# A change to a kernel

A Trainium2 kernel in raw Bass. Each change is traced through the code before it is run; then its result is given, and at the end why.

## The inputs

The reference program's inputs, by name, type and shape:

~~~text
L0_attn_x: float32 [4, 1024, 256]
L0_attn_miu_x: float32 [1, 1, 256]
L0_attn_lam: float32 [5, 1, 1, 256]
L0_attn_A: float32 [256, 160]
L0_attn_Bp: float32 [5, 32, 256]
L0_attn_td_miu: float32 [1, 1, 256]
L0_attn_tdA: float32 [256, 64]
L0_attn_tdB: float32 [64, 256]
L0_attn_u: float32 [4, 64]
L0_attn_Wk: float32 [256, 256]
L0_attn_Wv: float32 [256, 256]
L0_attn_Wr: float32 [256, 256]
L0_attn_Wo: float32 [256, 256]
L0_attn_Wg1: float32 [256, 160]
L0_attn_Wg2: float32 [160, 256]
L0_attn_gamma: float32 [256]
L0_attn_beta: float32 [256]
L0_ffn_Wr: float32 [256, 8]
L0_ffn_br: float32 [8]
L0_ffn_W1: float32 [8, 256, 512]
L0_ffn_b1: float32 [8, 512]
L0_ffn_W2: float32 [8, 512, 256]
L0_ffn_b2: float32 [8, 256]
~~~

## The kernel

This version passes the check below. Parts that the changes do not touch are left out, as marked.

~~~python
from contextlib import ExitStack
import numpy as np
import concourse.bass as bass
from concourse import mybir
F32 = mybir.dt.float32
F32R = mybir.dt.float32r
I32 = mybir.dt.int32
U32 = mybir.dt.uint32
ALU = mybir.AluOpType
ACT = mybir.ActivationFunctionType
AX = mybir.AxisListType
P = 128
NB, T, C = 4, 1024, 256
TOK = NB * T
CC = C // P
HEAD = 64
H2 = P // HEAD
NT = TOK // P
NCH = T // P
HID, E = 512, 8
HC = HID // P
LORA, NS = 32, 5
GR = NS * LORA
TDR = 64
GROUPS = CC * H2
EPS_LN = 1e-5
EPS_GN = 1e-5 * GROUPS
LEAF = 64
LEVELS = [0, 1, 2, 4, 8, 16, 32]
# ... lines 30 to 39 stand in the diff
SPARE = 3 * P
# ... lines 41 to 54 stand in the diff
WIDE = LEAF + LEAF // 2
LSTEP = 512 // (CC * UB)
NGROW = 7
# ... lines 58 to 60 left out
SHIFT = [4 + (P * c - 4) % NS for c in range(NCH)]
BASE = [(P * c + NS - f) // NS for c, f in enumerate(SHIFT)]
GSEG = NS * SEG
TC5 = NS * GSEG
GAP = 172
PAD, TAIL = 4, 184
ROWS = NB * (T + 1) + PAD
# ... lines 68 to 72 left out
def other(u, c):
    return (1, c) if u == 0 else (0, c + 1)
def nth(u, c, n):
    return 5 * seq(u, c) + n + 1
def program(nc, io):
    with ExitStack() as ctx:
        def sb(name, shape, dt=F32):
            return ctx.enter_context(nc.sbuf_tensor(name, shape, dt))
        xnf = sb("xnT", [P, PAD + CC * ROWS + TAIL])
        w1 = sb("w1", [P, E * CC * HID])
        w2 = sb("w2", [P, E * HC * C])
        b1c = sb("b1c", [P, E * HC])
# ... lines 85 to 87 left out
        wk, wr, wv, wo = (sb(n, [P, CC, C]) for n in ("wk", "wr", "wv", "wo"))
        wg1 = sb("wg1", [P, CC, GR])
        wg2x = sb("wg2x", [P, C], F32R)
        wg2 = sb("wg2", [P, C])
# ... lines 92 to 98 stand in the diff
        place = sb("place", [P, 2, NT], I32)
        placef = sb("placef", [P, 2, NT])
        src_row = sb("src_row", [P, FT], I32)
        dst_row = sb("dst_row", [P, FT], I32)
# ... lines 103 to 109 stand in the diff
        ba = sb("ba", [P, CC, UB, P])
        RK = sb("RK", [P, 4 * COLS])
        R, K = (RK[:, 2 * COLS * k:2 * COLS * (k + 1)].rearrange("p (u c b n) -> p u c b n", u=2, c=CC, b=UB) for k in range(2))
# ... lines 113 to 125 left out
        res = sb("res", [P, 2, UB, C])
        rows = sb("rows", [P, 4, C])
        xs, ys = rows[:, 0:2, :], rows[:, 2:4, :]
# ... lines 129 to 134 stand in the diff
        G2 = ctx.enter_context(nc.psum_tensor("G2", [P, 1024], F32))
        F2 = ctx.enter_context(nc.psum_tensor("F2", [P, 1024], F32))
        YB = ctx.enter_context(nc.psum_tensor("YB", [P, 1024], F32))
        G = [G2[:, 0:512], G2[:, 512:1024]]
        FA, FB = F2[:, 0:512], F2[:, 512:1024]
# ... lines 140 to 144 left out
        cd_d = nc.dram_tensor("cd_d", [NCH * 2 * LORA, NSEG * P], F32, kind="Internal").ap()
        gd_d = nc.dram_tensor("gd_d", [2 * 2 * LORA, UN], F32, kind="Internal").ap()
        s = {n: ctx.enter_context(nc.semaphore("s_" + n)) for n in (
            "cv cn c1 c2 w x0 x1 x2 x3 x4 x5 x6 x7 xk ck0 ck1 ck2 z_pool omx bn ag ve rs nm xna xnd xnp tr tc sc ws lg xx hm h hi lo "
            "four hg hf hc cx ls lgc lgt bst cst wvc ew1 ew2 "
            "step exp cnt cnb bw slot att ohp inv back srow drow ex "
            "cr0 cr1 "
# ... lines 152 to 158 stand in the diff
        def flat(a):
            return a.rearrange("p b n -> p (b n)")
# ... lines 161 to 164 left out
        def bcast(a, n):
            return a.rearrange("p (g o) -> p g o", o=1).broadcast_to([a.shape[0], a.shape[1], n])
        xnT = xnf[:, PAD:PAD + CC * ROWS].rearrange("p (c n) -> p c n", c=CC)[:, :, 0:NB * (T + 1)].rearrange("p c (b t) -> p c b t", b=NB)
        ident = con[:, IDN:IDN + P]
# ... lines 169 to 172 left out
        rout = flat(rows)[:, 0:NROUTE]
# ... lines 174 to 176 left out
        xtok = w2[:, 0:NT * C].rearrange("p (n c) -> p n c", n=NT)
        xxb = [w1[:, CC * NSEG * SEG * k:CC * NSEG * SEG * (k + 1)].rearrange("p (c n) -> p c n", c=CC) for k in range(2)]
        FAT = 2 * CC * NSEG * SEG
        HAT = FAT + 2 * TC5
# ... lines 181 to 186 stand in the diff
        cnt = small[:, 64:64 + E]
        lgs = w1s[:, 0, :, :].rearrange("p k n -> p (k n)")[:, 0:NT * E]
        wA = flat(z)[:, 0:CC * GR].rearrange("p (c n) -> p c n", c=CC)
# ... lines 190 to 207 left out
        def tokens_of(c, cc, shift):
            at = PAD + cc * ROWS + BASE[c] + shift - 1
# ... lines 210 to 214 left out
        def first_strips():
            found = []
            for b in range(UB):
                at = [GSEG * (UB * s + b) + SHIFT[0] - (b - s) % NS for s in range(NS)]
# ... lines 219 to 231 left out
        def own_columns(c):
            at = FAT + TC5 * (c % 2) + SHIFT[c]
# ... lines 234 to 236 left out
        def kept(c, t):
            own = cd_d[2 * LORA * c:2 * LORA * (c + 1), NS * P * t:NS * P * (t + 1)]
# ... lines 239 to 245 left out
        def tiles_of(h):
            f = list(range(FIRST[h], FIRST[h] + EACH[h]))
            return f if EACH[h] == 3 else [None] + f if h == 1 else [None] + f
        def short(h):
            return h < NU - 2 and EACH[h] == 2
        def totals(u, B):
            at = 0 if B == 1 else sum(COLS // b for b in (1, 2, 4, 8, 16, 32, 64) if b < B)
# ... lines 253 to 260 left out
        def tensor_program(pe):
# ... lines 262 to 324 left out
            def totals_back():
                oh = flat(res[:, 0, :, :])[:, 256:512]
# ... lines 327 to 331 left out
            def counts():
                oh = flat(res[:, 0, :, :])[:, 256:512]
# ... lines 334 to 386 left out
            def decay_up(u, c):
# ... lines 388 to 390 left out
                for cc in range(CC):
                    for h in range(H2):
                        for b in range(UB):
                            rows, at = slice(TDR * b, TDR * (b + 1)), slice(HEAD * h, HEAD * (h + 1))
# ... lines 395 to 433 left out
            def first_levels(u, c):
# ... lines 435 to 440 left out
                for cc in range(CC):
                    for b in range(UB):
                        for k in range(P // LEAF):
                            at = slice(LEAF * k, LEAF * (k + 1))
# ... lines 445 to 496 left out
            def read_out(u, c, b):
# ... lines 498 to 509 left out
                for cc in range(CC):
                    at = b * C + cc * P
                    for k in range(P // LEAF):
                        own = slice(LEAF * k, LEAF * (k + 1))
                        pe.matmul(Y[own, at:at + P], R[:, u, cc, b, own], S[:, u, b * CC + cc, :], start=True, stop=False, tile_position=(0, LEAF * k))
                    for h in range(H2):
                        for k in range(P // LEAF):
                            own = slice(LEAF * k, LEAF * (k + 1))
# ... lines 518 to 546 left out
            def gated_back(u, c):
                pe.wait_ge(s["z"], seq(u, c) + 1)
                for b in range(UB):
                    for cc in range(CC):
                        i1 = pe.transpose(Y[:, b * C + cc * P:b * C + (cc + 1) * P], z[:, b, cc * P:(cc + 1) * P], ident)
                i1.then_inc(s["zt"])
# ... lines 553 to 558 left out
            number = {}
            def tokens(f):
                pe.wait_ge(s[f"xs{f % 2}"], 16 * (f // 2 + 1))
                if f == 0:
                    pe.wait_ge(s["ex"], 1)
                    pe.wait_ge(s["back"], 1)
                else:
                    pe.wait_ge(s["fh"], f)
# ... lines 567 to 588 stand in the diff
                fa, fb, fc = tiles_of(h)
                v = other(u, c)
# ... lines 591 to 596 left out
                else:
# ... lines 598 to 600 left out
                    hidden(fa)
                    decay_down(u, c + 1)
                    state(u, c)
# ... lines 604 to 609 stand in the diff
                first_levels(*v)
                if fa is not None:
                    down(fa)
# ... lines 613 to 624 left out
                if fc is not None:
                    tokens(fc)
                receptance(u, c + 1)
                if fc is not None:
# ... lines 629 to 634 stand in the diff
                if fc is not None:
                    down(fc)
# ... lines 637 to 733 left out
        def vector_program(dve):
# ... lines 735 to 759 left out
            def shifted_half(u):
                for cc in range(CC):
                    dve.wait_ge(s["sc"], CC * u + cc + 1)
                    for b in range(UB):
                        own = half_of(codes_in(0, cc), u)[:, :, b, :]
# ... lines 765 to 776 left out
            def logits():
                dve.wait_ge(s["lgt"], 1)
                dve.wait_ge(s["c1"], 48)
                dve.tensor_tensor(Lg, LL[:, :].rearrange("p (t e) -> p t e", e=LORA)[:, :, 0:E],
                                  brr[:, :].rearrange("p (o e) -> p o e", o=1).broadcast_to([P, NT, E]), ALU.add).then_inc(s["ls"])
            def weights():
                dve.wait_ge(s["c2"], 80)
                dve.tensor_copy(bst[:, :, :], braw).then_inc(s["bst"])
                dve.wait_ge(s["bst"], 1)
                at = slice(2 * LORA, 4 * LORA)
                dve.tensor_tensor(bst[at, :, :], braw[at, :, :], bst[at, :, :].bitcast(F32), ALU.subtract).then_inc(s["bst"])
            def centred():
# ... lines 789 to 791 left out
                dve.tensor_reduce(mwv, wv3, AX.X, ALU.add).then_inc(s["cst"])
                dve.wait_ge(s["cst"], 1)
                dve.tensor_scalar(mwv, mwv, 1.0 / HEAD, None, ALU.mult).then_inc(s["cst"])
# ... lines 795 to 797 left out
                at = slice(2 * LORA, 4 * LORA)
                dve.tensor_tensor(wg2x[at, :], raw[at, :], wg2x[at, :].bitcast(F32), ALU.subtract).then_inc(s["gx"])
                dve.wait_ge(s["cst"], 2)
                dve.tensor_tensor(wv3, wv3, bcast(mwv, HEAD), ALU.subtract).then_inc(s["wvc"])
            def area(n):
                return flat(res[:, n // 2, :, :])[:, 256 * (n % 2):256 * (n % 2) + 256].rearrange("p (t e) -> p t e", e=E)
# ... lines 804 to 810 stand in the diff
                dve.wait_ge(s["step"], n)
            def less_maximum():
                dve.wait_ge(s["ls"], 1)
                step(1, dve.tensor_reduce(m1, Lg, AX.X, ALU.max))
                dve.tensor_tensor(ex, Lg, bcast(m1, E), ALU.subtract).then_inc(s["step"])
            def probabilities():
                dve.wait_ge(s["exp"], 1)
                step(3, dve.tensor_reduce(m1, ex, AX.X, ALU.add))
                dve.reciprocal(m1, m1).then_inc(s["step"])
            def largest():
                dve.wait_ge(s["step"], 4)
                dve.tensor_tensor(ex, ex, bcast(m1, E), ALU.mult).then_inc(s["ve"])
                dve.wait_ge(s["ve"], NJ + 1)
                dve.tensor_reduce(prob[:, :], ex, AX.X, ALU.max).then_inc(s["ve"])
                dve.wait_ge(s["ve"], NJ + 2)
                dve.tensor_tensor(oh, ex, bcast(prob[:, :], E), ALU.is_equal).then_inc(s["ve"])
                dve.wait_ge(s["ve"], NJ + 3)
                dve.wait_ge(s["c2"], 80)
                dve.tensor_tensor(oh, oh, rank8, ALU.mult).then_inc(s["ve"])
                dve.wait_ge(s["ve"], NJ + 4)
                dve.tensor_reduce(m1, oh, AX.X, ALU.max).then_inc(s["ve"])
# ... lines 832 to 850 stand in the diff
                dve.tensor_scalar(place[:, 0, :], slot[:, :], 7, None, ALU.logical_shift_right).then_inc(s["slot"])
                dve.tensor_scalar(place[:, 1, :], slot[:, :], P - 1, None, ALU.bitwise_and).then_inc(s["slot"])
                dve.wait_ge(s["slot"], 3)
                dve.tensor_copy(placef[:, :, :], place[:, :, :]).then_inc(s["slot"])
# ... lines 855 to 861 stand in the diff
                dve.tensor_tensor(at_tile[:, :, FT:2 * FT], to, bcast(prob[:, :], FT), ALU.mult).then_inc(s["att"])
                dve.wait_ge(s["att"], 2)
                dve.tensor_tensor(to, to, bcast(rout[:, ROW:ROW + NT], FT), ALU.mult).then_inc(s["att"])
            def at_rows(g):
                iota = rout[:, IOTA:IOTA + P].rearrange("p (o n) -> p o n", o=1).broadcast_to([P, 8, P])
                dve.tensor_tensor(at_row[:, 8 * g:8 * g + 8, :], iota, bcast(placef[:, 1, 8 * g:8 * g + 8], P), ALU.is_equal).then_inc(s["ohp"])
            def table():
                dve.wait_ge(s["inv"], 4)
                dve.tensor_copy(of_row[:, :, :], FA[:, 0:2 * FT].rearrange("p (x f) -> p f x", x=2)).then_inc(s["back"])
            def rows_of_tiles():
                dve.wait_ge(s["back"], 1)
                dve.tensor_copy(src_row[:, :], of_row[:, :, 0]).then_inc(s["srow"])
                dve.scalar_tensor_tensor(spare[:, :], of_row[:, :, 0], 0.0, con[:, SPARE:SPARE + 1].broadcast_to([P, FT]), ALU.is_equal, ALU.mult).then_inc(s["drow"])
# ... lines 875 to 886 stand in the diff
                dve.wait_ge(s["mm"], nth(u, c, n))
                dve.wait_ge(s["ba"], q + 1)
# ... lines 889 to 907 left out
            def added(u, c, n):
                dve.wait_ge(s["m"], nth(u, c, n))
                buf = mixture(u, c, n)
                dve.tensor_tensor(buf, buf, xunit(u, c, 1), ALU.add).then_inc(s["x"])
            def key(u, c):
# ... lines 913 to 917 left out
                dve.scalar_tensor_tensor(flat4(K[:, u]), D[:, u, 0:COLS], 1.0, bank(u, c, "k")[:, :], ALU.min, ALU.mult).then_inc(s["k"])
            def level(u, c, li):
                q = seq(u, c)
                dve.wait_ge(s["lev"], NVISIT * q + (1 if li < 2 else 2 if li < 5 else 3))
                if li == 5:
                    dve.wait_ge(s["big"], q + 1)
                if li:
                    dve.wait_ge(s["a"], NLEV * q + li)
                elif q:
# ... lines 927 to 933 stand in the diff
                    n = LEAF // (2 * B)
# ... lines 935 to 941 stand in the diff
                i = (1, 2, 4, 8, 16, 32, 64).index(B)
                if B == 1:
# ... lines 944 to 947 left out
                if B in SAVED:
                    dve.wait_ge(s["sv"], NSAVE * q + SAVED.index(B) + 1)
# ... lines 950 to 961 left out
                dve.tensor_tensor(totals(u, 2 * B), tt[:, :, 0], tt[:, :, 1], ALU.mult).then_inc(s["gr"])
# ... lines 963 to 985 left out
            def variance(u, c):
                q = seq(u, c)
                dve.wait_ge(s["sq"], q + 1)
                dve.tensor_reduce(gv, heads(squared(u, c)), AX.X, ALU.add).then_inc(s["va"])
                dve.wait_ge(s["va"], q + 1)
                dve.tensor_scalar(gv, gv, 1.0 / HEAD, EPS_GN, ALU.mult, ALU.add).then_inc(s["gv"])
            def normed(u, c):
# ... lines 993 to 996 left out
                dve.tensor_tensor(heads(flat(yn)), heads(Y[:, :]), bcast(gy, HEAD), ALU.mult).then_inc(s["yg"])
            def affine(u, c):
                q = seq(u, c)
                dve.wait_ge(s["yg"], q + 1)
                dve.tensor_tensor(yn[:, :, :], yn[:, :, :], gab[:, 0:1, :].broadcast_to([P, UB, C]), ALU.mult).then_inc(s["ym"])
                dve.wait_ge(s["ym"], q + 1)
                dve.tensor_tensor(yn[:, :, :], yn[:, :, :], gab[:, 1:2, :].broadcast_to([P, UB, C]), ALU.add).then_inc(s["yb"])
            def gated(u, c):
                q = seq(u, c)
                dve.wait_ge(s["gg"], q + 1)
                dve.wait_ge(s["yb"], q + 1)
                dve.tensor_tensor(flat(z), flat(yn), BB[:, :], ALU.mult).then_inc(s["z"])
# ... lines 1009 to 1014 stand in the diff
                if f > 1:
                    dve.wait_ge(s[f"ys{f % 2}"], 16 * (f // 2))
                dve.scalar_tensor_tensor(ys[:, f % 2, :], FB[:, 0:C], of_row[:, f, 1:2], b2t[:, f % 2, :], ALU.mult, ALU.add).then_inc(s["fy"])
            def half(h):
                u, c = h % 2, h // 2
                fa, fb, fc = tiles_of(h)
                v = other(u, c)
                mixed(u, c + 1, 0)
                added(u, c + 1, 0)
# ... lines 1024 to 1029 stand in the diff
                add_state(u, c)
                grow(*v, 1)
                levels(*v, 0)
                if fa is not None:
# ... lines 1034 to 1046 left out
                if fb is not None:
                    expert_out(fb)
                levels(*v, 2, 3, 4)
# ... lines 1050 to 1055 stand in the diff
                    expert_out(fc)
            dve.wait_ge(s["z_pool"], 1)
            dve.wait_ge(s["cv"], 16)
            dve.tensor_scalar(omx, vec[:, MX:MX + CC], -1.0, 1.0, ALU.mult, ALU.add).then_inc(s["omx"])
# ... lines 1060 to 1191 left out
        def scalar_program(act):
# ... lines 1193 to 1256 left out
            def exponentials():
                ex = flat(res[:, 0, :, :])[:, 0:256]
# ... lines 1259 to 1318 left out
            def block(u, c):
                q = seq(u, c)
                act.wait_ge(s["lev"], NVISIT * (q + 1))
                if q > 1:
                    act.wait_ge(s["y"], q - 1)
                act.activation(AT[0:LEAF, u, :, :, :, LEAF:P].rearrange("p h c b n -> p (h c b) n"), pairs[0:LEAF, :, 0:LEAF], ACT.Copy).then_inc(s["big"])
            def spread(u, c):
                act.wait_ge(s["a"], NLEV * (seq(u, c) + 1))
                for k in range(P // LEAF):
                    at = slice(LEAF * k, LEAF * (k + 1))
# ... lines 1329 to 1331 left out
            def key_back(u, c):
# ... lines 1333 to 1336 left out
                act.activation(flat(Kt), BB[:, :], ACT.Copy).then_inc(s["kt"])
            def squares(u, c):
                q = seq(u, c)
                act.wait_ge(s["y"], q + 1)
                if 0 < q < NU - 1:
                    act.wait_ge(s["om"], q)
                act.activation(squared(u, c), Y[:, :], ACT.Square).then_inc(s["sq"])
            def gated_back(u, c):
                act.wait_ge(s["zt"], seq(u, c) + 1)
                act.activation(flat(zT), Y[:, :], ACT.Copy).then_inc(s["zc"])
            def out(u, c):
                q = seq(u, c)
                act.wait_ge(s["om"], q + 1)
                if c:
# ... lines 1351 to 1357 stand in the diff
            def first_bias():
                act.wait_ge(s["ex"], 1)
                e = act.value_load(expert[0:1, 0:1], min_val=0, max_val=E - 1)
                act.dma_start(b2t[:, 0, :], io["b2"][bass.ds(e * C, C)].partition_broadcast(P)).then_inc(s["b20"], 16)
            number = {}
            def tokens(f):
                act.wait_ge(s["fxt"], f + 1)
# ... lines 1365 to 1385 stand in the diff
                fa, fb, fc = tiles_of(h)
                v = other(u, c)
# ... lines 1388 to 1392 left out
                else:
                    tokens(fa)
# ... lines 1395 to 1410 stand in the diff
                saved(*v, 4)
# ... lines 1412 to 1418 stand in the diff
                saved(*v, 32)
# ... lines 1420 to 1436 stand in the diff
            act.dma_start(con[:, :], io["con"]).then_inc(s["cn"], 16)
            for dst, src in ((wrt, io["Wr"].rearrange("(c p) n -> p c n", p=P)),
                             (wA, io["A"].rearrange("(c p) n -> p c n", p=P)), (brr[:, :], io["br"].partition_broadcast(P))):
# ... lines 1440 to 1511 left out
            tokens(LAST[0])
            last_bias(LAST[0])
            saved(1, c, 2)
# ... lines 1515 to 1521 stand in the diff
            saved(1, c, 32)
            rectified(LAST[1])
# ... lines 1524 to 1530 stand in the diff
            out(0, c)
            rectified(LAST[2])
            gated_back(1, c)
            out(1, c)
        def gpsimd_program(pool):
            def inverse_deviation(j):
                rs = moments_of(j)[2]
                pool.wait_ge(s["ve"], j + 1)
                pool.tensor_tensor(rs, rs, mhalf[:, 0:1].broadcast_to([P, 4]), ALU.pow).then_inc(s["rs"])
            def normalise(j):
                st, mv, rs, nm = moments_of(j)
                pool.wait_ge(s["rs"], j + 1)
                pool.tensor_scalar(xtok[:, 4 * j + 3, :], xall[:, 4 * j + 3, :], mv[:, 3, 0:1], rs[:, 3:4], ALU.subtract, ALU.mult).then_inc(s["xnp"])
# ... lines 1544 to 1579 left out
            def half(h):
                u, c = h % 2, h // 2
                fa, fb, fc = tiles_of(h)
# ... lines 1583 to 1631 left out
        def sync_program(sp):
# ... lines 1633 to 1647 left out
            def keep_gate(u, c):
                sp.wait_ge(s["th"], seq(u, c) + 1)
                sp.wait_ge(s["tx"], seq(u, c) + 1)
                if c:
                    sp.wait_ge(s[f"gr{u}"], GRN * c)
                own = gd_d[2 * LORA * u:2 * LORA * (u + 1), :]
                for t in range(4):
                    sp.dma_start(own[:, QT * t:QT * (t + 1)].rearrange("(x r) n -> r x n", x=2), ghl[LORA * t:LORA * (t + 1), u, :, :]).then_inc(s[f"gd{u}"], 16)
            def gate(u, c):
                sp.wait_ge(s[f"gd{u}"], GDN * (c + 1))
                if c:
                    sp.wait_ge(s["gg"], seq(u, c) - 1)
                for k in range(2):
                    sp.dma_start(tgx[2 * LORA * k:2 * LORA * (k + 1), u, :].bitcast(F32), gd_d[2 * LORA * u:2 * LORA * (u + 1), :]).then_inc(s[f"gr{u}"], 16)
            def out_is_x(k):
                if k < NCH:
                    at = slice(NB * P * k, NB * P * (k + 1))
                    sp.dma_start(io["out"][at, :], io["x"][at, :]).then_inc(s["out"], 16)
                else:
                    sp.dma_start(io["out"][TOK:TOK + P, :], io["x"][0:P, :]).then_inc(s["out"], 16)
# ... lines 1668 to 1684 stand in the diff
            for q in range(4):
                sp.dma_start(braw[LORA * q:LORA * (q + 1), :, :], io["Bp"].rearrange("s r c -> r s c")).then_inc(s["c2"], 16)
            sp.dma_start(rout, io["rout"]).then_inc(s["c2"], 16)
            for dst, src in (
                    (tdA[:, :, :], io["tdA"].rearrange("(c p) n -> p c n", p=P)), *((tdB[TDR * b:TDR * (b + 1), :], io["tdB"]) for b in range(UB)),
                    (wk[:, :, :], io["WkT"].rearrange("(c p) n -> p c n", p=P)),
                    (wv[:, :, :], io["WvT"].rearrange("(c p) n -> p c n", p=P)),
                    (wr[:, :, :], io["WrT"].rearrange("(c p) n -> p c n", p=P)),
                    (wg1[:, :, :], io["Wg1"].rearrange("(c p) n -> p c n", p=P)),
# ... lines 1694 to 1700 stand in the diff
            for j in range(NJ):
                sp.wait_ge(s["xna"], j + 1)
                sp.wait_ge(s["xnd"], j + 1)
                sp.wait_ge(s["xnp"], j + 1)
                sp.dma_start(xkr[j, :, :, :], xtok[:, 4 * j:4 * j + 4, :]).then_inc(s["xk"], 16)
# ... lines 1706 to 1708 left out
            sp.wait_ge(s["ck0"], CSN)
# ... lines 1710 to 1714 left out
            sp.wait_ge(s["ck1"], CSN)
# ... lines 1716 to 1726 left out
            gate(1, 0)
            codes(1, 1)
# ... lines 1729 to 1742 stand in the diff
            gate(1, NCH - 1)
            for f in LAST[1:]:
                bias(f)
            sp.wait_ge(s["out"], 16 * (NCH + 1))
            sp.wait_ge(s["st0"], 16 * NCH)
            sp.wait_ge(s["st1"], 16 * NCH)
            for u in range(2):
                sp.wait_ge(s[f"ys{u}"], 16 * ((FT + 1 - u) // 2))
# ... lines 1751 to 1755 left out
def constants():
    con = np.zeros((P, NCONST), np.float32)
    con[:, IDN:IDN + P] = np.eye(P)
    a = np.arange(P)
    rout = np.zeros((P, NROUTE), np.float32)
# ... lines 1761 to 1777 stand in the diff
    return con, rout, msk, before
def kernel(**inp):
# ... lines 1780 to 1782 left out
    con, rout, msk, before = constants()
# ... lines 1784 to 1786 left out
    arrays = {
        "x": g["a_x"].reshape(TOK, C), "con": con, "rout": rout, "msk": msk, "before": before, "vec": vec,
        "gamma": g["a_gamma"].reshape(C), "beta": g["a_beta"].reshape(C),
# ... lines 1790 to 1796 stand in the diff
    io = {k: nc.dram_tensor(f"in_{k}", v.shape, mybir.dt.from_np(v.dtype), kind="ExternalInput").ap()
          for k, v in arrays.items()}
    io["out"] = nc.dram_tensor("out", (TOK + P, C), F32, kind="ExternalOutput").ap()
# ... lines 1800 to 1802 left out
~~~

## The check

Each version is built for the chip and then run in the instruction-level simulator with its race detector on. The run must end, and the outputs must be finite and agree with the reference within bounds. A version can fail by a data race, a semaphore race, a deadlock, NaN or inf, wrong values, a read of memory that it has not written, or a refusal by the build. The simulator fills memory that was never written with NaN and refuses most reads of bytes that still belong to an earlier tile.

## Change 1, to the kernel above

~~~diff
--- before.py
+++ after.py
@@ -30,10 +30,25 @@
 UB = NB // 2
 UN = UB * P
 NU = 2 * NCH
-FT = (TOK + E * (P - 1)) // P
-EACH = [0 if h == 0 else 2 if h % 6 == 1 else 3 for h in range(NU - 2)]
+QR = P // 4
+FULL = -(-(TOK - E * (P - 1)) // P)
+QUADS = -(-((TOK - FULL * P + E * (QR - 1)) // QR) // 4)
+FT = FULL + QUADS
+NENTRY = FULL + 4 * QUADS
+EACH = [0 if h == 0 else 3 if 2 <= h <= 6 else 2 for h in range(NU - 2)]
 FIRST = [sum(EACH[:h]) for h in range(NU - 1)]
 LAST = list(range(FIRST[-1], FT))
+QUAD = [FIRST[h] for h in range(2, 7)] + [FIRST[h] + 1 for h in range(8, 12)]
+assert len(QUAD) == QUADS and len(LAST) == 3
+def quads_to(f):
+    return sum(q < f for q in QUAD)
+def fulls_to(f):
+    return f - quads_to(f)
+def entry(f):
+    return FULL + 4 * quads_to(f) if f in QUAD else fulls_to(f)
+FULLS = [f for f in range(FT) if f not in QUAD]
+def bias_landed(f):
+    return sum(64 if n in QUAD else 16 for n in range(f % 2, f + 1, 2))
 MX, TDM, UU, LAM = [CC * n for n in range(4)]
 NVEC = LAM + CC * NS
 IDN, TRI, ONE = 0, P, 2 * P
@@ -41,14 +56,14 @@
 LOW = SPARE + 1
 NCONST = LOW + 1
 RANK8 = 0
-TILE_AT = RANK8 + E * NT
-TILE_NO = TILE_AT + E * NT
-IOTA = TILE_NO + FT * (E - 1)
-ROW = IOTA + P
+IOTA = RANK8 + E * NT
+TILE_ID = IOTA + P
+ROW = TILE_ID + FT
 NROUTE = ROW + NT
 COLS = CC * UN
 CHUNK_TOT = sum(COLS // B for B in (1, 2, 4, 8, 16, 32, 64))
 NLEV = len(LEVELS)
+NMASK = LEAF + (NLEV - 1) * (LEAF // 2)
 NVISIT = 3
 NSAVE = 4
 SAVED = (2, 4, 16, 32)
@@ -92,7 +107,7 @@
         vec = sb("vec", [P, NVEC])
         gab = sb("gab", [P, 2, C])
         con = sb("con", [P, NCONST])
-        msk = sb("msk", [P, len(LEVELS), LEAF], U32)
+        msk = sb("msk", [P, NMASK], U32)
         brr = sb("brr", [P, E])
         S = sb("S", [P, 2, UB * CC, P])
         slot = sb("slot", [P, NT], I32)
@@ -103,7 +118,8 @@
         spare = sb("spare", [P, FT])
         of_row = sb("of_row", [P, FT, 2])
         prob = sb("prob", [P, NT])
-        expert = sb("expert", [1, FT], I32)
+        expert = sb("expert", [1, NENTRY], I32)
+        whole = sb("whole", [P, E], I32)
         small = sb("small", [P, 96])
         cd = sb("cd", [P, 2, NS, UN])
         mix = sb("mix", [P, 3, CC, UB, P])
@@ -129,6 +145,7 @@
         xsT = sb("xsT", [P, CC, P])
         w1s = sb("w1s", [P, CC, HC, P])
         hsT = sb("hsT", [P, HC, P])
+        hq = sb("hq", [P, HID])
         b2t = sb("b2t", [P, 2, C])
         gn2 = sb("gn2", [P, 2, UB * GROUPS])
         gv, gy = (gn2[:, n, :] for n in range(2))
@@ -152,7 +169,7 @@
             "ba mm m x tA tw tB d km k vm v rm r gm tg th tx gx gd0 gd1 gr0 gr1 "
             "ru lev a gr sv big spread "
             "kT kt y sq S_dec sm S_new gg va gv gy yg ym yb z zt zc om o st0 st1 "
-            "xs0 xs1 b20 b21 bp fxt fx fw fhm fh fym fy ys0 ys1 "
+            "wf0 wf1 wq1 wq2 b1q fq fqt xs0 xs1 b20 b21 bp fxt fx fw fhm fh fym fy ys0 ys1 "
             "out").split()}
         def cvec(col, cc):
             return vec[:, col + cc:col + cc + 1]
@@ -181,6 +198,9 @@
         codes_f = [w1[:, FAT + TC5 * k:FAT + TC5 * (k + 1)] for k in range(2)]
         codes_hl = [w1[:, HAT + 2 * NS * P * k:HAT + 2 * NS * P * (k + 1)].rearrange("p (x i n) -> p x i n", x=2, i=NS) for k in range(3)]
         wAs = xxb[1].rearrange("p c n -> p (c n)")[:, 0:2 * CC * GR].rearrange("p (x c n) -> p x c n", x=2, c=CC)
+        first_of = [w1s, w1[:, 7 * CC * HID:8 * CC * HID].rearrange("p (c k n) -> p c k n", c=CC, k=HC)]
+        w1q = w1[:, 0:4 * CC * HID].rearrange("p (t c n) -> p t c n", t=4, c=CC)
+        w2q = w1[:, 4 * CC * HID:7 * CC * HID].rearrange("p (t k n) -> p t k n", t=3, k=HC)
         before = w1s[:, 1, 1, :]
         always = w1s[:, 1, 2, 0:E].rearrange("p (o e) -> p o e", o=1)
         totT = flat(res[:, 1, :, :])[:, 256:512]
@@ -567,22 +587,46 @@
                 for cc in range(CC):
                     i1 = pe.transpose(FA[:, cc * P:(cc + 1) * P], xs[:, f % 2, cc * P:(cc + 1) * P], ident)
                 i1.then_inc(s["fxt"])
-                number[f] = pe.value_load(expert[0:1, f:f + 1], min_val=0, max_val=E - 1)
+                number[f] = pe.value_load(expert[0:1, entry(f):entry(f) + 1], min_val=0, max_val=E - 1)
             def hidden(f):
                 pe.wait_ge(s["fx"], f + 1)
                 if f:
                     pe.wait_ge(s["fy"], f)
-                pe.wait_ge(s["fw"], f + 1)
-                for k in range(HC):
+                if f in QUAD:
+                    pe.wait_ge(s["wq1"], 64 * (quads_to(f) + 1))
                     for cc in range(CC):
-                        i1 = pe.matmul(FB[:, k * P:(k + 1) * P], w1s[:, cc, k, :], xsT[:, cc, :], start=(cc == 0), stop=(cc == 1))
+                        for t in range(4):
+                            at = slice(QR * t, QR * (t + 1))
+                            i1 = pe.matmul(FB[at, 0:HID], xsT[:, cc, at], w1q[:, t, cc, :],
+                                           start=(cc == 0), stop=(cc == 1), tile_position=(0, QR * t))
+                else:
+                    i = fulls_to(f)
+                    pe.wait_ge(s[f"wf{i % 2}"], 16 * (i // 2 + 1))
+                    for k in range(HC):
+                        for cc in range(CC):
+                            i1 = pe.matmul(FB[:, k * P:(k + 1) * P], first_of[i % 2][:, cc, k, :], xsT[:, cc, :], start=(cc == 0), stop=(cc == 1))
                 i1.then_inc(s["fhm"])
+            def turned(f):
+                if f in QUAD:
+                    pe.wait_ge(s["fq"], quads_to(f) + 1)
+                    for k in range(HC):
+                        i1 = pe.transpose(FB[:, k * P:(k + 1) * P], hq[:, k * P:(k + 1) * P], ident)
+                    i1.then_inc(s["fqt"])
             def down(f):
                 pe.wait_ge(s["fh"], f + 1)
                 if f == 0:
                     pe.wait_ge(s["ew2"], 128)
+                if f in QUAD:
+                    pe.wait_ge(s["wq2"], 48 * (quads_to(f) + 1))
                 for k in range(HC):
-                    i1 = pe.matmul(FB[:, 0:C], hsT[:, k, :], w2[:, bass.ds(number[f] * (HC * C) + k * C, C)], start=(k == 0), stop=(k == HC - 1))
+                    own = w2[:, bass.ds(number[f] * (HC * C) + k * C, C)]
+                    if f in QUAD:
+                        for t in range(4):
+                            at = slice(QR * t, QR * (t + 1))
+                            i1 = pe.matmul(FB[at, 0:C], hsT[:, k, at], w2q[:, t - 1, k, :] if t else own,
+                                           start=(k == 0), stop=(k == HC - 1), tile_position=(0, QR * t))
+                    else:
+                        i1 = pe.matmul(FB[:, 0:C], hsT[:, k, :], own, start=(k == 0), stop=(k == HC - 1))
                 i1.then_inc(s["fym"])
             def half(h):
                 u, c = h % 2, h // 2
@@ -604,6 +648,8 @@
                 mixed(u, c + 1, 2)
                 read_out(u, c, 0)
                 read_out(u, c, 1)
+                if fa is not None:
+                    turned(fa)
                 decay_up(u, c + 1)
                 if short(h):
                     state(u, c)
@@ -629,6 +675,7 @@
                     hidden(fc)
                 last_levels(*v)
                 gated_back(u, c)
+                turned(fc)
                 gate_down(u, c + 1)
                 if not short(h + 1):
                     output(u, c)
@@ -804,7 +851,11 @@
             ex, oh, pre = (area(n) for n in range(3))
             Lg = lgs.rearrange("p (t e) -> p t e", e=E)
             m1 = small[:, 0:NT]
-            tl, en = small[:, 32:40], small[:, 40:48]
+            flat_of = lgs[:, 0:4 * E]
+            fin, tl, fex, qn = (flat_of[:, E * n:E * (n + 1)] for n in range(4))
+            fboth = flat_of.rearrange("p (k e) -> p k e", e=E)[:, 0:3:2, :]
+            starts = flat_of[:, E:3 * E]
+            qin, c31 = small[:, 32:40], small[:, 40:48]
             rank8 = rout[:, RANK8:RANK8 + NT * E].rearrange("p (t e) -> p t e", e=E)
             def step(n, i1):
                 i1.then_inc(s["step"])
@@ -832,19 +883,32 @@
                 dve.wait_ge(s["ve"], NJ + 5)
                 dve.tensor_tensor(oh, rank8, bcast(m1, E), ALU.is_equal).then_inc(s["step"])
             def tiles_of_experts():
-                cmp = lgs.rearrange("p (e j) -> p e j", e=E)
-                tile_at = rout[:, TILE_AT:TILE_AT + E * NT].rearrange("p (e j) -> p e j", e=E)
                 dve.wait_ge(s["step"], 6)
-                step(7, dve.tensor_tensor(cmp, bcast(cnt, NT), tile_at, ALU.is_gt))
-                step(8, dve.tensor_reduce(tl, cmp, AX.X, ALU.add))
-                step(9, dve.tensor_tensor_scan(en, tl, tl, 0.0, ALU.add, ALU.bypass))
-                step(10, dve.tensor_tensor(tl, en, tl, ALU.subtract))
-                step(11, dve.tensor_scalar(tl, tl, float(P), None, ALU.mult))
+                dve.tensor_scalar(c31, cnt, float(QR - 1), None, ALU.add)
+                step(7, dve.tensor_copy(whole[:, :], cnt))
+                step(8, dve.tensor_scalar(whole[:, :], whole[:, :], 7, None, ALU.logical_shift_right))
+                step(9, dve.tensor_copy(tl, whole[:, :]))
+                step(10, dve.tensor_tensor_scan(fin, tl, tl, 0.0, ALU.add, ALU.bypass))
+                step(11, dve.tensor_tensor(fex, fin, tl, ALU.subtract))
+                step(12, dve.tensor_scalar(fboth, fboth, float(FULL), None, ALU.min))
+                step(13, dve.tensor_tensor(tl, fin, fex, ALU.subtract))
+                step(14, dve.scalar_tensor_tensor(whole[:, :], tl, -float(P), c31, ALU.mult, ALU.add))
+                step(15, dve.tensor_scalar(whole[:, :], whole[:, :], 5, None, ALU.logical_shift_right))
+                step(16, dve.tensor_copy(qn, whole[:, :]))
+                step(17, dve.tensor_tensor_scan(qin, qn, qn, 0.0, ALU.add, ALU.bypass))
+                step(18, dve.tensor_tensor(qn, qin, qn, ALU.subtract))
+                step(19, dve.tensor_scalar(starts, starts, float(P), None, ALU.mult))
+                step(20, dve.scalar_tensor_tensor(qn, qn, float(QR), tl, ALU.mult, ALU.subtract))
+                step(21, dve.scalar_tensor_tensor(qn, qn, float(P * FULL), fex, ALU.add, ALU.subtract))
             def places():
-                step(12, dve.tensor_tensor(pre, pre, tl.rearrange("p (o e) -> p o e", o=1).broadcast_to([P, NT, E]), ALU.add))
+                every = lambda a: a.rearrange("p (o e) -> p o e", o=1).broadcast_to([P, NT, E])
+                step(22, dve.tensor_tensor(ex, pre, every(tl), ALU.is_ge))
+                dve.tensor_tensor(pre, pre, every(fex), ALU.add)
+                step(23, dve.tensor_tensor(ex, ex, every(qn), ALU.mult))
+                step(24, dve.tensor_tensor(pre, pre, ex, ALU.add))
             def slots():
-                step(13, dve.tensor_tensor(pre, pre, oh, ALU.mult))
-                step(14, dve.tensor_reduce(m1, pre, AX.X, ALU.add))
+                step(25, dve.tensor_tensor(pre, pre, oh, ALU.mult))
+                step(26, dve.tensor_reduce(m1, pre, AX.X, ALU.add))
                 dve.tensor_copy(slot[:, :], m1).then_inc(s["slot"])
             def places_of_tiles():
                 dve.wait_ge(s["slot"], 1)
@@ -855,7 +919,7 @@
                 dve.wait_ge(s["slot"], 4)
                 dve.wait_ge(s["xk"], 16 * (NJ + 1))
                 dve.wait_ge(s["tr"], NJ)
-                iota = rout[:, IOTA:IOTA + FT].rearrange("p (o f) -> p o f", o=1).broadcast_to([P, NT, FT])
+                iota = rout[:, TILE_ID:TILE_ID + FT].rearrange("p (o f) -> p o f", o=1).broadcast_to([P, NT, FT])
                 to = at_tile[:, :, 0:FT]
                 dve.tensor_tensor(to, iota, bcast(placef[:, 0, :], FT), ALU.is_equal).then_inc(s["att"])
                 dve.wait_ge(s["att"], 1)
@@ -875,12 +939,14 @@
                 dve.wait_ge(s["drow"], 1)
                 dve.scalar_tensor_tensor(dst_row[:, :], of_row[:, :, 0], -1.0, spare[:, :], ALU.add, ALU.add).then_inc(s["drow"])
             def experts_of_tiles():
-                tno = rout[0:1, TILE_NO:TILE_NO + FT * (E - 1)].rearrange("p (j e) -> p j e", e=E - 1)
-                w2c = flat(res[0:1, 1, :, :])[:, 0:FT * (E - 1)].rearrange("p (j e) -> p j e", e=E - 1)
-                ef = small[0:1, 0:FT]
+                own = flat(res[0:1, 1, :, :])
+                ends = own[:, 0:NENTRY * (E - 1)].rearrange("p (j e) -> p j e", e=E - 1)
+                ef = own[:, NENTRY * (E - 1):NENTRY * E]
+                to_end = lambda a, n: a[0:1, 0:E - 1].rearrange("p (o e) -> p o e", o=1).broadcast_to([1, n, E - 1])
                 dve.wait_ge(s["slot"], 1)
-                step(15, dve.tensor_tensor(w2c, tno, en[0:1, 0:E - 1].rearrange("p (o e) -> p o e", o=1).broadcast_to([1, FT, E - 1]), ALU.is_ge))
-                step(16, dve.tensor_reduce(ef, w2c, AX.X, ALU.add))
+                dve.tensor_tensor(ends[:, 0:FULL, :], bcast(rout[0:1, IOTA:IOTA + FULL], E - 1), to_end(fin, FULL), ALU.is_ge)
+                step(27, dve.tensor_tensor(ends[:, FULL:NENTRY, :], bcast(rout[0:1, IOTA:IOTA + 4 * QUADS], E - 1), to_end(qin, 4 * QUADS), ALU.is_ge))
+                step(28, dve.tensor_reduce(ef, ends, AX.X, ALU.add))
                 dve.tensor_copy(expert[:, :], ef).then_inc(s["ex"])
             def mixed(u, c, n):
                 q = seq(u, c)
@@ -927,7 +993,7 @@
                     dve.wait_ge(s["spread"], q)
                 to = AP_[:, :, :, :, :].rearrange("p h c b n -> p (h c b) n")
                 if li == 0:
-                    m = msk[:, 0:1, :].broadcast_to([P, GROUPS * UB, LEAF])
+                    m = msk[:, 0:LEAF].rearrange("p (o n) -> p o n", o=1).broadcast_to([P, GROUPS * UB, LEAF])
                     dve.copy_predicated(to, m, pairs[:, :, 0:LEAF]).then_inc(s["a"])
                 else:
                     B = LEVELS[li]
@@ -935,7 +1001,7 @@
                     at = {1: LEAF, 2: 0, 3: LEAF // 2, 4: WIDE, 5: LEAF, 6: WIDE}[li]
                     now = pairs[:, :, at:at + LEAF // 2]
                     to = to.rearrange("p g (n h t) -> p g n h t", h=2, t=B)[:, :, :, 1, :]
-                    m = msk[:, li, 0:LEAF // 2].rearrange("p (o n t) -> p o n t", o=1, t=B).broadcast_to([P, GROUPS * UB, n, B])
+                    m = msk[:, LEAF + (li - 1) * (LEAF // 2):LEAF + li * (LEAF // 2)].rearrange("p (o n t) -> p o n t", o=1, t=B).broadcast_to([P, GROUPS * UB, n, B])
                     dve.copy_predicated(to, m, now.rearrange("p g (n t) -> p g n t", t=B)).then_inc(s["a"])
             def grow(u, c, B):
                 q = seq(u, c)
@@ -1009,6 +1075,11 @@
             def gate_terms(u, c):
                 dve.wait_ge(s["th"], seq(u, c) + 1)
                 dve.tensor_tensor(ghl[:, u, 1, :].bitcast(F32R), tg[:, u, UN:UN + QT], ghl[:, u, 0, :], ALU.subtract).then_inc(s["tx"])
+            def biased(f):
+                if f in QUAD:
+                    dve.wait_ge(s["fhm"], f + 1)
+                    dve.wait_ge(s["b1q"], 64 * (quads_to(f) + 1))
+                    dve.tensor_tensor(hq[:, :], FB[:, 0:HID], hq[:, :], ALU.add).then_inc(s["fq"])
             def expert_out(f):
                 dve.wait_ge(s["fym"], f + 1)
                 dve.wait_ge(s["bp"], f + 1)
@@ -1024,6 +1095,8 @@
                 gate_terms(*v)
                 mixed(u, c + 1, 1)
                 added(u, c + 1, 1)
+                if fa is not None:
+                    biased(fa)
                 mixed(u, c + 1, 2)
                 added(u, c + 1, 2)
                 decay_state(u, c)
@@ -1050,6 +1123,7 @@
                 grow(*v, 32)
                 added(u, c + 1, 4)
                 gated(u, c)
+                biased(fc)
                 grow(*v, 64)
                 levels(*v, 5, 6)
                 if fc is not None:
@@ -1351,7 +1425,7 @@
                     act.wait_ge(s[f"st{u}"], 16 * c)
                 act.activation(flat(res[:, u, :, :]), BB[:, :], ACT.Copy).then_inc(s["o"])
             def last_bias(f):
-                act.wait_ge(s[f"b2{f % 2}"], 16 * (f // 2 + 1))
+                act.wait_ge(s[f"b2{f % 2}"], bias_landed(f))
                 if f == 0:
                     act.wait_ge(s["back"], 1)
                 act.activation(b2t[:, f % 2, :], b2t[:, f % 2, :], ACT.Copy, scale=of_row[:, f, 1:2]).then_inc(s["bp"])
@@ -1365,21 +1439,22 @@
                 if f:
                     act.wait_ge(s["fhm"], f)
                 act.activation(xsT[:, :, :].rearrange("p c n -> p (c n)"), FA[:, 0:C], ACT.Copy).then_inc(s["fx"])
-                number[f] = act.value_load(expert[0:1, f:f + 1], min_val=0, max_val=E - 1)
-            def weights(f):
-                if f:
-                    act.wait_ge(s["fhm"], f)
+                if f not in QUAD:
+                    number[f] = act.value_load(expert[0:1, entry(f):entry(f) + 1], min_val=0, max_val=E - 1)
+            def rectified(f):
+                if f in QUAD:
+                    act.wait_ge(s["fqt"], quads_to(f) + 1)
                 else:
-                    act.wait_ge(s["ew1"], 144)
-                    act.wait_ge(s["ex"], 1)
-                n = act.value_load(expert[0:1, f:f + 1], min_val=0, max_val=E - 1)
-                act.activation(w1s[:, :, :, :].rearrange("p c k n -> p (c k n)"), w1[:, bass.ds(n * (CC * HID), CC * HID)], ACT.Copy).then_inc(s["fw"])
-            def rectified(f):
-                act.wait_ge(s["fhm"], f + 1)
+                    act.wait_ge(s["fhm"], f + 1)
                 if f:
                     act.wait_ge(s["fym"], f)
-                for k in range(HC):
-                    i1 = act.activation(hsT[:, k, :], FB[:, k * P:(k + 1) * P], ACT.Relu, bias=b1c[:, bass.ds(number[f] * HC + k, 1)])
+                else:
+                    act.wait_ge(s["ew1"], 16)
+                if f in QUAD:
+                    i1 = act.activation(hsT[:, :, :].rearrange("p k n -> p (k n)"), FB[:, 0:HID], ACT.Relu)
+                else:
+                    for k in range(HC):
+                        i1 = act.activation(hsT[:, k, :], FB[:, k * P:(k + 1) * P], ACT.Relu, bias=b1c[:, bass.ds(number[f] * HC + k, 1)])
                 i1.then_inc(s["fh"])
             def half(h):
                 u, c = h % 2, h // 2
@@ -1395,16 +1470,13 @@
                     spread(u, c)
                     last_bias(fa)
                     key_back(u, c)
-                    rectified(fa)
                     decay_down(u, c + 1)
                 bonus(*v)
+                squares(u, c)
                 if fa is not None:
-                    weights(fa + 1)
-                squares(u, c)
+                    rectified(fa)
                 decay(u, c + 1)
                 saved(*v, 2)
-                if h == 1:
-                    weights(0)
                 if fb is not None:
                     tokens(fb)
                     last_bias(fb)
@@ -1412,7 +1484,6 @@
                 value(u, c + 1)
                 if fb is not None:
                     rectified(fb)
-                    weights(fb + 1)
                 saved(*v, 16)
                 if fc is not None:
                     tokens(fc)
@@ -1420,17 +1491,19 @@
                 if fc is not None:
                     last_bias(fc)
                 receptance(u, c + 1)
-                if fc is not None:
+                if fc in QUAD:
+                    block(*v)
+                    gated_back(u, c)
                     rectified(fc)
-                gated_back(u, c)
-                block(*v)
+                else:
+                    rectified(fc)
+                    gated_back(u, c)
+                    block(*v)
                 if h == NU - 3:
                     bonus(u, c + 1)
                 gate_down(u, c + 1)
                 if h == NU - 3:
                     spread(*v)
-                if fc is not None:
-                    weights(fc + 1)
                 if not short(h + 1):
                     out(u, c)
             act.dma_start(vec[:, :], io["vec"]).then_inc(s["cv"], 16)
@@ -1515,7 +1588,6 @@
             saved(1, c, 4)
             squares(0, c)
             rectified(LAST[0])
-            weights(LAST[1])
             saved(1, c, 16)
             tokens(LAST[1])
             last_bias(LAST[1])
@@ -1524,7 +1596,6 @@
             block(1, c)
             gated_back(0, c)
             spread(1, c)
-            weights(LAST[2])
             tokens(LAST[2])
             last_bias(LAST[2])
             squares(1, c)
@@ -1668,17 +1739,42 @@
             def bias(f):
                 if f > 1:
                     sp.wait_ge(s["fy"], f - 1)
-                e = sp.value_load(expert[0:1, f:f + 1], min_val=0, max_val=E - 1)
-                sp.dma_start(b2t[:, f % 2, :], io["b2"][bass.ds(e * C, C)].partition_broadcast(P)).then_inc(s[f"b2{f % 2}"], 16)
+                n = 4 if f in QUAD else 1
+                for t in range(n):
+                    e = sp.value_load(expert[0:1, entry(f) + t:entry(f) + t + 1], min_val=0, max_val=E - 1)
+                    sp.dma_start(b2t[P // n * t:P // n * (t + 1), f % 2, :], io["b2"][bass.ds(e * C, C)].partition_broadcast(P // n)).then_inc(s[f"b2{f % 2}"], 16)
+            def first_weights(i):
+                if i > 1:
+                    sp.wait_ge(s["fhm"], FULLS[i - 2] + 1)
+                e = sp.value_load(expert[0:1, i:i + 1], min_val=0, max_val=E - 1)
+                sp.dma_start(first_of[i % 2].rearrange("p c k n -> p c (k n)"),
+                             io["W1"][bass.ds(e * C, C), :].rearrange("(c p) n -> p c n", p=P)).then_inc(s[f"wf{i % 2}"], 16)
+            def quarters(n):
+                if n:
+                    sp.wait_ge(s["fhm"], QUAD[n - 1] + 1)
+                    sp.wait_ge(s["fqt"], n)
+                    sp.wait_ge(s["fym"], QUAD[n - 1] + 1)
+                for t in range(4):
+                    at = FULL + 4 * n + t
+                    e = sp.value_load(expert[0:1, at:at + 1], min_val=0, max_val=E - 1)
+                    sp.dma_start(w1q[:, t, :, :], io["W1"][bass.ds(e * C, C), :].rearrange("(c p) n -> p c n", p=P)).then_inc(s["wq1"], 16)
+                    if t:
+                        sp.dma_start(w2q[:, t - 1, :, :], io["W2"][bass.ds(e * HID, HID), :].rearrange("(k p) n -> p k n", p=P)).then_inc(s["wq2"], 16)
+                    sp.dma_start(hq[QR * t:QR * (t + 1), :], io["b1"][bass.ds(e * HID, HID)].partition_broadcast(QR)).then_inc(s["b1q"], 16)
             def half(h):
                 u, c = h % 2, h // 2
                 if c + 1 + u < NCH:
                     codes(1 - u, c + 1 + u)
                 keep_gate(*other(u, c))
-                for f in tiles_of(h):
-                    if f is not None:
-                        bias(f + 1)
-                gate(*other(u, c))
+                own = [f for f in tiles_of(h) if f is not None]
+                for f in own:
+                    if f - 1 in QUAD and quads_to(f) < QUADS:
+                        quarters(quads_to(f))
+                    bias(f + 1)
+                    if f not in QUAD and fulls_to(f) + 2 < FULL:
+                        first_weights(fulls_to(f) + 2)
+                    if f == own[0]:
+                        gate(*other(u, c))
             for j in range(NJ):
                 load(j)
             sp.dma_start(w1s[:, 1, 1:3, :], io["before"].rearrange("p (k n) -> p k n", k=2)).then_inc(s["bw"], 16)
@@ -1694,7 +1790,7 @@
                     (wo[:, :, :], io["WoT"].rearrange("(c p) n -> p c n", p=P)),
                     (wg2[:, :], io["Wg2"][0:P, :]), (sq[:, 0, :], io["Wg2"][P:2 * P, :]),
                     (gab[:, 0, :], io["gamma"].partition_broadcast(P)), (gab[:, 1, :], io["beta"].partition_broadcast(P)),
-                    (msk[:, :, :], io["msk"])):
+                    (msk[:, :], io["msk"])):
                 sp.dma_start(dst, src).then_inc(s["w"], 16)
             sp.wait_ge(s["z_pool"], 2)
             sp.dma_start(xn_d[0:1, :], hsT[0:1, 0:CC, :]).then_inc(s["xk"], 16)
@@ -1729,14 +1825,15 @@
             for k in range(3):
                 sp.wait_ge(s[f"ck{k}"], CSN * ((NCH + 2 - k) // 3))
             sp.dma_start(b1c[:, :], io["b1c"]).then_inc(s["ew1"], 16)
-            for e in range(E):
-                sp.dma_start(w1[:, e * CC * HID:(e + 1) * CC * HID].rearrange("p (c n) -> p c n", c=CC),
-                             io["W1"][e].rearrange("(c p) n -> p c n", p=P)).then_inc(s["ew1"], 16)
             for e in (7, 0, 1, 2, 3, 4, 5, 6):
                 if e < 4:
                     sp.wait_ge(s["inv"], e + 1)
                 sp.dma_start(w2[:, e * HC * C:(e + 1) * HC * C].rearrange("p (c n) -> p c n", c=HC),
-                             io["W2"][e].rearrange("(c p) n -> p c n", p=P)).then_inc(s["ew2"], 16)
+                             io["W2"][e * HID:(e + 1) * HID, :].rearrange("(c p) n -> p c n", p=P)).then_inc(s["ew2"], 16)
+            sp.wait_ge(s["ex"], 1)
+            first_weights(0)
+            first_weights(1)
+            quarters(0)
             for h in range(1, NU - 2):
                 half(h)
             keep_gate(1, NCH - 1)
@@ -1761,17 +1858,17 @@
     con[:, TRI:TRI + P] = a[:, None] < a[None]
     con[:, ONE:ONE + P] = 1
     rout[:, RANK8:RANK8 + NT * E] = np.tile(E - np.arange(E), NT)
-    rout[:, TILE_AT:TILE_AT + E * NT] = np.tile(P * np.arange(NT), E)
-    rout[:, TILE_NO:IOTA] = np.repeat(np.arange(FT), E - 1)
-    rout[:, IOTA:ROW] = a
+    rout[:, IOTA:TILE_ID] = a
+    rout[:, TILE_ID:ROW] = [FULL + quads_to(f) if f in QUAD else fulls_to(f) for f in range(FT)]
     rout[:, ROW:] = 1 + P * np.arange(NT) + a[:, None]
     con[:, SPARE] = 1 + TOK + a
     con[:, LOW] = -(a // LORA % 2)
-    msk = np.zeros((P, len(LEVELS), LEAF), np.uint32)
+    msk = np.zeros((P, NMASK), np.uint32)
     s, t = (a % LEAF)[:, None], np.arange(LEAF)[None]
     for n, B in enumerate(LEVELS):
         at = (s == t) if B == 0 else (s // (2 * B) == t // (2 * B)) & (s % (2 * B) < B) & (t % (2 * B) >= B)
-        msk[:, n, 0:LEAF if B == 0 else LEAF // 2] = at if B == 0 else at.reshape(P, -1, 2, B)[:, :, 1].reshape(P, LEAF // 2)
+        own = slice(0, LEAF) if B == 0 else slice(LEAF + (n - 1) * (LEAF // 2), LEAF + n * (LEAF // 2))
+        msk[:, own] = at if B == 0 else at.reshape(P, -1, 2, B)[:, :, 1].reshape(P, LEAF // 2)
     before = np.zeros((P, 2 * P), np.float32)
     before[:, 0:P] = (a[:, None] // E < a[None] // E) & (a[:, None] % E == a[None] % E)
     before[:, P:P + E] = a[:, None] % E == np.arange(E)
@@ -1790,7 +1887,7 @@
         "A": g["a_A"], "Bp": g["a_Bp"], "tdA": g["a_tdA"], "tdB": g["a_tdB"],
         "WkT": g["a_Wk"].T, "WvT": g["a_Wv"].T, "WrT": g["a_Wr"].T, "WoT": g["a_Wo"].T,
         "Wg1": g["a_Wg1"], "Wg2": four(g["a_Wg2"], 0), "Wr": np.pad(g["f_Wr"], ((0, 0), (0, LORA - E))), "br": g["f_br"].reshape(E),
-        "W1": g["f_W1"], "W2": g["f_W2"], "b1c": g["f_b1"].reshape(E * HC, P).T, "b2": g["f_b2"].reshape(E * C),
+        "b1": g["f_b1"].reshape(E * HID), "W1": g["f_W1"].reshape(E * C, HID), "W2": g["f_W2"].reshape(E * HID, C), "b1c": g["f_b1"].reshape(E * HC, P).T, "b2": g["f_b2"].reshape(E * C),
     }
     arrays = {k: np.ascontiguousarray(v) for k, v in arrays.items()}
     nc = _bacc.Bacc("TRN2", target_bir_lowering=False, num_devices=1)
~~~

### Trace

1. Hunks, in order.
   - Constants: QR, FULL, QUADS, FT, NENTRY, EACH, FIRST, LAST, QUAD, and the helpers `entry`, `fulls_to`, `bias_landed`.
   - `rout` columns and NMASK; `msk` becomes flat.
   - `expert` widens to NENTRY. `whole` and `hq` (2 KiB a partition) are new.
   - Semaphores wf0 wf1 wq1 wq2 b1q fq fqt are added. Views `first_of`, `w1q`, `w2q` over `w1s`/`w1`.
   - PE: `hidden`, `turned`, `down`, and two calls of `turned` in `half`.
   - DVE: flat/quarter arithmetic (steps 7 to 28), `TILE_ID`, `experts_of_tiles`, mask slices, `biased` with two calls.
   - ACT: `bias_landed`, `rectified`, removal of `weights` and its calls, reordering in `half`.
   - SP: `bias` in quarters, `first_weights`, `quarters`, `half`, prologue loads.
   - Host: `rout`, `msk`, reshaped W1, W2, b1.

2. Constants by hand. FULL = ceil((4096 - 1016)/128) = ceil(24.06) = 25. QUADS: (896 + 248)//32 = 35, in fours 9. FT = 34, NENTRY = 61. EACH is 0, 2, then 3 for h = 2..6, then 2 for h = 7..13: total 2 + 15 + 14 = 31. FIRST runs 0,0,2,5,8,11,14,17,19,21,23,25,27,29,31; LAST = [31,32,33]. QUAD = [2,5,8,11,14,20,22,24,26], nine entries, so both asserts hold. FULLS has 25 tiles; tile 33 has `fulls_to(33)` = 24. Quads sit at `fa` for h = 2..6 and at `fc` for h = 8..11, the places where `turned` and `biased` are called.

3. Views of w1. It has 8*2*512 = 8192 columns. `w1q` takes 0..4095, `w2q` 4096..7167, `first_of[1]` 7168..8191. They are disjoint and fill it. `first_of[0]` is `w1s`, which also holds `lgs`, `before` and `always`. Could the first DMA overwrite `fin` in `lgs` early? `sp.wait_ge(s["ex"], 1)` precedes `first_weights(0)`, and `ex` is raised by the DVE copy that follows step 28, the last printed read of `fin`. That closes the printed part.

4. Slot arithmetic. `fboth` picks segments 0 and 2, which are `fin` and `fex`, capped at 25. `starts` is `tl` and `fex`, scaled by 128. After step 21, `qn` = 32*exclusive quarters - tl + 3200 - fex. A token past its full tiles then gets pre + fex + qn = pre - tl + 3200 + 32*quarters, the right row of a quad. Step 12 changes `fin` and step 13 derives the capped `tl`, so `c31 - 128*tl` counts the remainder. Quarters total at most 35 of 36.

5. Scratch of `experts_of_tiles`. `ends` is 61*7 = 427 columns and `ef` ends at 488, within 512 of `res[0:1, 1]`. `pre` there was last read by step 26. `rout` is now 450 columns, all inside `xs`, where the former TILE_NO started at column 512, in `ys`. Could a gather of tile 1 into `xs[:, 1]` overtake the DVE read of `IOTA`? The place of that call against `rows_of_tiles`, and the pool's waits, are in lines left out. The question remains open and only possible.

6. Quad in PSUM. `hidden(2)` writes `FB[at, 0:HID]` for four 32-partition slices, start at cc = 0. The Trainium skill's PSUM page gives a `first_mm` zero region of one bank by the quadrants written, so the four interleaved groups do not clear each other. Each output starts at 0/32/64/96, equal to its column tile. Then `biased` reads FB after `fhm`, `turned` overwrites FB only after `fq`, ACT reads after `fqt`, and `down` waits `fh`. The chain is ordered at each link.

7. Buffers of `quarters`. For n = 1 it waits fhm >= 3, fqt >= 1, fym >= 3: tile 2's reads of `w1q`, `hq` and `w2q`. Per quad wq1 gains 64, wq2 48, b1q 64, and the waits use those multiples. In h = 2 it is issued at f = 3. In h = 6, f = 15 issues n = 5; in h = 9, f = 21 issues n = 6; at f = 27 `quads_to` is 9 and none is issued. All nine quads get loads.

8. Biases. b2 of a quad gains 64, matched by `bias_landed`. SP issues `bias(f + 1)` for f up to 30, hence up to 31, then `for f in LAST[1:]: bias(f)` gives 32 and 33. Every bias is issued.

9. Does every full tile likewise get its first-layer weights? The issues are `first_weights(0)`, `first_weights(1)`, and in `half`: `if f not in QUAD and fulls_to(f) + 2 < FULL: first_weights(fulls_to(f) + 2)`. First trip, h = 1: f = 0 issues 2 after fhm >= 1, f = 1 issues 3. Middle, h = 8: f = 19 has index 14 and issues 16, waiting fhm >= FULLS[14] + 1 = 20. Last, h = 13 (`range(1, NU - 2)`): own = [29, 30]; f = 29 has index 20 and issues 22; f = 30 has index 21 and issues 23.

10. Index 24 would be issued by f = 31, whose index is 22, but 31 is in LAST and no `half` visits it. The tail after the loop is `keep_gate(1, NCH - 1)`, `gate(1, NCH - 1)`, the two biases, then the final waits. It contains no `first_weights`. The function is local to `sync_program`, and the removed ACT call `weights(LAST[2])` has no replacement for this tile.

11. Consequence. wf0 is raised by even indices 0, 2, ..., 22: twelve DMAs, 192. `hidden(33)` has i = 24 and executes `pe.wait_ge(s["wf0"], 16 * (24 // 2 + 1))` = 208. Tile 32 has index 23 on wf1: twelve DMAs, 192, and it waits 16*12 = 192, which is met. PE therefore stops at tile 33. The PE tail is left out, but ACT prints `rectified(LAST[2])`, which waits fhm >= 34, an increment made only by `hidden(33)`. SP's last wait on `ys1` also needs tile 33.

12. Earlier stalls are checked briefly. In h = 2, DVE `biased(2)` needs `hidden(2)`, which PE places before `mixed(u, c + 1, 2)`; ACT `rectified(2)` follows `squares`, fed by `read_out` before `turned`. No cycle shows. SP's `gate` follows the first own tile, where `bias(fa + 1)` needs only earlier outputs. The SBUF total cannot be formed; net growth is near 1.3 KiB.

13. Weighing. The missing load of full tile 24 is certain on every schedule. The `xs`/`IOTA` overlap of step 5 is only possible and rests on unseen lines. The forecast is a hang in the tail, with PE held at wf0 >= 208 against 192.

Verdict before the run: it deadlocks (chance of passing: 3 in 100).

### Result

The version deadlocked.

~~~text
DeadlockException: Deadlock detected!
simulate(): machine quiescent with 37 timeline(s) still parked — deadlock:
  Core 0: PE is stuck at I-6333 (Matmult, kernel.py:607): s_wf0 (Sem216) is 192 and must be >= 208. Everything found on this core that adds to it has run; SP I-13948 (DMACopy, kernel.py:1750) is the last in program order.
  Core 0: DVE is stuck at I-8793 (EventSemaphore, just before kernel.py:1074): s_gg (Sem202) is 15 and must be >= 16. PE I-6347 (Matmult, kernel.py:565) would add 1, but comes 12 instructions after I-6333, where PE is stuck.
  Core 0: SP is stuck at I-14029 (EventSe
~~~

## Trying a fix

Steps 9 to 11 found it: PE's Matmult at kernel.py:607 is `hidden(33)`, needing s_wf0 208 against 192 from twelve even loads. SP line 1750 is the DMA in `first_weights`. DVE's s_gg 15 follows from PE; SP's entry is cut. The tail must load index 24.

~~~diff
--- before.py
+++ after.py
@@ -1841,4 +1841,5 @@
             for f in LAST[1:]:
                 bias(f)
+            first_weights(FULL - 1)
             sp.wait_ge(s["out"], 16 * (NCH + 1))
             sp.wait_ge(s["st0"], 16 * NCH)
~~~

Index 24 makes thirteen even loads, so `wf0` reaches 208. Its wait is `fhm` >= FULLS[22] + 1 = 32, after tile 31 has read `first_of[0]`; `bias(33)` before it waits only for `fy` >= 32, so no cycle forms. No space is added. The remaining risk is wrong values or a second fault in the unseen tail after tile 33, such as a missing wait; the earlier tiles already ran, which weighs toward a pass. Chance of passing: 85 in 100.

The patched version passed the check.

The run confirms the cause: with one more even load the check passes. It was not run on a chip. The patch cures the fault, since tile 33's weights are loaded. It orders the load later than the buffer needs: `first_weights(FULL - 1)` stands behind the `fy` >= 32 wait of `bias(33)`, though its buffer asks only for `fhm` >= 32. Directly after `gate(1, NCH - 1)` would likely do too, though that rests on the unseen tail. The check did not report the `xs`/`IOTA` pair of step 5; it was not run on a chip.

## Why change 1 failed

The rule comes from the code: each full tile's wait in `hidden` counts only the `first_weights` loads of its own index parity, so every full tile needs a load. Before the change `w1` held every expert's first layer, and ACT's `weights` copied from it, in the tail too. A chip would hang as well (not run): the Trainium skill's page "Debugging Trainium Hangs" names unsatisfiable semaphore waits as a cause.

The trace in hindsight. Steps 9 to 11 decided it, and the run bore them out. Step 3 has one false phrase: "step 28, the last printed read of `fin`". That read is the `to_end(fin, FULL)` comparison just before step 27; step 28 reduces `ends`. The conclusion stands, since both precede the `ex` increment.

Step 5 rested on left-out lines: the `xs`/`IOTA` question. The patched version keeps those printed lines, so the check did not object; that settles nothing for a chip. Step 12's search for an earlier stall is supported by PE having reached tile 33. Its space total was not formed, but the build went through.

To carry over. When loads are issued ahead from a loop whose last tiles run in a separate tail, count the loads on each semaphore against the wait of the last tile that waits on it. Check that the work of each removed tail call is still done wherever it is still needed.
